# A change to a kernel

A Trainium2 kernel in raw Bass. Each change is traced through the code before it is run; then its result is given, and at the end why.

## The inputs

From the reference program:

~~~python
kernel_name = 'mk_gnn_resnorm_d4_gnn_r16_52c12a'
~~~

The reference program's inputs, by name, type and shape:

~~~text
x: float32 [6250, 32]
src: int32 [200000]
dst: int32 [200000]
edge_attr_16: float32 [200000, 16]
edge_attr_2: float32 [200000, 2]
edge_attr_32: float32 [200000, 32]
L0_gnn_eps: float32 [1]
L1_gnn_beta: float32 [1]
L2_gnn_weight: float32 [25, 32, 32]
L2_gnn_root_weight: float32 [32, 32]
L2_gnn_bias: float32 [32]
L3_gnn_edge_W: float32 [5, 16, 8]
L3_gnn_edge_b: float32 [5, 8]
L3_gnn_pre_W: float32 [5, 4, 24, 8]
L3_gnn_pre_b: float32 [5, 4, 8]
L3_gnn_post_W: float32 [5, 4, 32, 8]
L3_gnn_post_b: float32 [5, 4, 8]
L3_gnn_lin_W: float32 [5, 32, 32]
L3_gnn_lin_b: float32 [5, 32]
~~~

## The kernel

This version passes the check below. Parts that the changes do not touch are left out, as marked.

~~~python
from contextlib import ExitStack
import concourse.bass as bass
from concourse import mybir
F32 = mybir.dt.float32
I32 = mybir.dt.int32
BF16 = mybir.dt.bfloat16
F16 = mybir.dt.float16
ALU = mybir.AluOpType
ACT = mybir.ActivationFunctionType
AXX = mybir.AxisListType.X
NN = 6250
NC = 49
NP = 128 * NC
E = 200000
J = 1568
NE = 128 * J
C = 56
NCH = J // C
H = 14
NG = J // H
GR = 7
# ... lines 22 to 29 stand in the diff
C1 = 28
N1 = J // C1
class Chain:
    def __init__(self, sem):
        self.sem, self.n = sem, 0
    def up(self, instruction):
        self.n += 1
        return self.n
class Named:
    def __init__(self, make, tag, names, ended=()):
        self.sems, self.base = {}, {}
        free = list(ended)
        for n in names.split():
            self.sems[n], self.base[n] = free.pop(0) if free else (make(f"{tag}_{n}"), 0)
    def __getitem__(self, name):
        return self.sems[name]
    def at(self, name, value):
        return self.sems[name], self.base[name] + value
    def over(self, **ended):
        return [(self.sems[n], self.base[n] + v) for n, v in ended.items()]
def program(nc, x, src, dst, ea16, ea2, ea32, eps, beta, w2, root2, bias2,
            eW, eb, pW, pb, poW, pob, lW, lb, out):
    ctx = ExitStack()
    with ctx:
        ctx.enter_context(nc.allow_non_contiguous_dma(reason="small weights, flags and index rows"))
        def sem(name):
            return ctx.enter_context(nc.semaphore(name))
        def dram(name, shape, dt=F32):
            return nc.dram_tensor(name, shape, dt, kind="Internal").ap()
        def sb(st, name, shape, dt=F32):
            return st.enter_context(nc.sbuf_tensor(name, shape, dt))
        U = {"src": dram("U_src", [NE, 1], I32), "dst": dram("U_dst", [NE, 1], I32),
             "a2": dram("U_a2", [NE, 2]), "a16": dram("U_a16", [NE, 16]), "a32": dram("U_a32", [NE, 32])}
        R = dram("R", [NE, 52])
        KT = dram("KT", [J, 128], BF16)
        KG = dram("KG", [J, 128], F16)
        AT = dram("AT", [16 * J, 128])
        T0 = dram("T0", [NP, 32])
        T1 = dram("T1", [NP, 33])
        NH = dram("NH", [NP, 32])
        Y = dram("Y", [NP * 16, 128])
# ... lines 71 to 77 left out
        ps = [ctx.enter_context(nc.psum_tensor(f"ps{i}", [128, 512], F32)) for i in range(4)]
# ... lines 79 to 115 left out
        class Ones:
            def __init__(self, st_, tag, full):
# ... lines 118 to 121 left out
                if full:
                    self.AT = [sb(st_, tag + f"AT{i}", [128, H, 128]) for i in range(2)]
# ... lines 124 to 158 left out
        stb = sb(ctx, "stb", [128, 4, NC])
# ... lines 160 to 206 left out
        with ExitStack() as ph:
# ... lines 208 to 215 left out
            ev = sb(ph, "l1e", [128, C1])
# ... lines 217 to 229 left out
            bm = sb(ph, "bm", [128, 8])
            BO = sb(ph, "bo", [32, 5, 4, 32])
            LW = sb(ph, "lw", [32, 5, 32])
            LB_ = sb(ph, "lbb", [128, 5, 32])
            POB = sb(ph, "pobc", [32, 5])
        with ExitStack() as ph:
            w2s = sb(ph, "w2s", [32, 16, 4, 32])
            rt = sb(ph, "rt", [32, 32])
            bb = sb(ph, "bb", [128, 32])
            XT2 = sb(ph, "xt2", [32, NC * 128])
            Yb = [sb(ph, f"yb{i}", [128, 2048]) for i in range(2)]
            q_ti = sb(ph, "qti", [128, J], I32)
            q_kf = sb(ph, "qkf", [128, J])
            q_rk = sb(ph, "qrk", [128, J])
            q_lo = sb(ph, "qlo", [128, J])
            q_g = sb(ph, "qg", [128, J])
            q_lob = sb(ph, "qlob", [128, J], BF16)
            q_hib = sb(ph, "qhib", [128, J], BF16)
            q_ktb = [sb(ph, f"qktb{i}", [128, 128], F16) for i in range(2)]
            q_e = [sb(ph, f"qe{i}", [128, C * 16]) for i in range(2)]
            q_et = [sb(ph, f"qet{i}", [128, 7, 128]) for i in range(2)]
        early.close()
        with ExitStack() as ph:
            lasts = sb(ph, "lasts", [128, NC], I32)
            feqs = sb(ph, "feqs", [128, 1], I32)
            pes = sb(ph, "pes", [128, 4])
            cTs = sb(ph, "cTs", [64, 128])
            wTs = sb(ph, "wTs", [64, 128])
            ks = sb(ph, "m01s", [128, J])
            t4 = sb(ph, "t4", [128, J, 4], I32)
            kf2 = sb(ph, "kf2", [128, J])
            q2 = sb(ph, "q2", [128, J])
            pli2 = sb(ph, "pli2", [128, 1], I32)
            plf2 = sb(ph, "plf2", [128, 1])
            G2 = [sb(ph, f"l2g{i}", [128, C1, 4, 32]) for i in range(3)]
            P2 = sb(ph, "l2p", [128, C1, 4, 32])
            wt = sb(ph, "l2w", [128, C1, 4])
            on = sb(ph, "l2n", [128, C1, 2])
            O2 = [sb(ph, f"l2o{i}", [128, C1, 32]) for i in range(2)]
            F2 = Fix(ph, "f2")
        with ExitStack() as ph:
# ... lines 271 to 277 stand in the diff
            O3 = [sb(ph, f"l3o{i}", [128, C, 64]) for i in range(2)]
            Z, ZT = ([t_[:, :, :].rearrange("p a b -> p (a b)")[:, 896 * i:896 * i + 896].rearrange(
                "p (a b) -> p a b", b=128) for i in range(2)] for t_ in G3)
            XT = [OF[0][0:32, :, :].rearrange("p a b -> p (a b)")[:, 896 * i:896 * i + 896].rearrange(
                "p (a b) -> p a b", b=128) for i in range(2)]
            QN = OF[1][:, :, :].rearrange("p a b -> p (a b)")[:, 0:PG * PH * 32].rearrange("p (a b) -> p a b", b=32)
            QR = [O3[1][:, 0:50, :].rearrange("p a b -> p (a b)")[:, 1600 * i:1600 * i + 1600].rearrange(
                "p (a b) -> p a b", b=32) for i in range(2)]
# ... lines 286 to 292 stand in the diff
        s_const = sem("const_made")
        s_dst, s_src, s_x = sem("dst_loaded"), sem("src_loaded"), sem("x_loaded")
        s_a32, s_a16, s_a2 = sem("a32_loaded"), sem("a16_loaded"), sem("a2_loaded")
        s_pads, s_zeroed = sem("pad_rows_stored"), sem("starts_zeroed")
        od = Named(sem, "order", "vec keys sum")
        met, met_sort = sem("all_met"), sem("all_met_in_sort")
        RANK = ("split oh used cnted base first p_oh at m1 hist cs csr lk red lb0 lb1 rows_t rows_c rows_w0 rows_w1")
        ra, rb, rd = Named(sem, "sorted", RANK), Named(sem, "bysrc", RANK), Named(sem, "bydst", "oh used cnted base first")
        def ranked(r):
            return r.over(split=1, oh=NG, used=NG, cnted=2, base=1, first=1, p_oh=NG, at=NG, m1=NG, hist=J + 1, cs=J,
                          csr=J, lk=NG, red=2 * NG, lb0=8 * NG, lb1=8 * NG, rows_t=13, rows_c=13, rows_w0=112,
                          rows_w1=96)
        sk = Named(sem, "sortkeys", "keys vec")
        so = Named(sem, "reorder", "pl0 pl1 packed ql0 ql1 unpacked qs0 qs1", ranked(ra))
        ss = Named(sem, "scattered", "sc0 sc1")
        sg = Named(sem, "seg", "vec keys pe pt out")
        sh = Named(sem, "segsrc", "vec keys pe pt out", sg.over(vec=2, keys=32, pe=1, pt=2, out=1))
        s_srcs, s_xin = sem("srcs_here"), sem("x_here")
        vec = sem("vector_chain")
        f_ = Named(sem, "fix", "row lastT carry carryT new back")
        ngs = [sem(f"node_rows_{g}") for g in range(NGR)]
        s_np = sem("node_places")
        ln = Named(sem, "norm", "var root")
        z0 = Named(sem, "l0", "g0 g1 e0 e1 added relu mask scan lay o0 o1")
        z1 = Named(sem, "l1", "sq root tab hat tabd hatd g0 g1 g2 k0 starts s0 s1 fill score ev em prod scan o0 o1 "
                              "cells celld sent0 sent1 row lastT fa fea fb feb carry carryT ma mea fixed")
        w3 = Named(sem, "w3", "zero loaded mm made", rd.over(oh=NG, used=NG, cnted=2, base=1))
# ... lines 320 to 326 stand in the diff
                   + z1.over(root=2, tab=2, hat=1, tabd=16, hatd=16, s0=16 * 28, s1=16 * 28, fill=N1, score=2 * N1,
                             ev=N1, em=N1, prod=N1, scan=N1, o0=16 * 28, o1=16 * 28, cells=16, celld=512,
                             lastT=2, fa=1, fea=1, fb=1, feb=1, carry=2, carryT=2))
        def meet(e, k):
            e.sem_inc(met, 1)
            e.wait_ge(met, 5 * k + 5)
        def meet_sort(e, k):
            e.sem_inc(met_sort, 1)
            e.wait_ge(met_sort, 5 * k + 5)
        def consts_g(e):
            e.memset(ident[:, :], 0.0).then_inc(s_const, 1)
            e.wait_ge(s_const, 1)
            e.affine_select(out=ident[:, :], in_=ident[:, :], compare_op=ALU.not_equal, fill=1.0, base=0,
                            pattern=[[-1, 128]], channel_multiplier=1).then_inc(s_const, 1)
            e.memset(slt[:, :], 1.0).then_inc(s_const, 1)
            e.wait_ge(s_const, 3)
            e.affine_select(out=slt[:, :], in_=slt[:, :], compare_op=ALU.is_gt, fill=0.0, base=0,
                            pattern=[[1, 128]], channel_multiplier=-1).then_inc(s_const, 1)
            e.iota(ioti[:, :], [[1, 128]], base=0, channel_multiplier=0).then_inc(s_const, 1)
            e.iota(iotpi[:, :], [[0, 1]], base=0, channel_multiplier=1).then_inc(s_const, 1)
            e.iota(nodei[:, :], [[1, NC]], base=0, channel_multiplier=NC).then_inc(s_const, 1)
            e.memset(padi[:, :], NP - 1).then_inc(s_const, 1)
            e.memset(zer[:, :], 0.0).then_inc(s_const, 1)
        def consts_v(e, vc):
            e.wait_ge(s_const, 4)
            vc.up(e.tensor_copy(trib[:, :], slt[:, :]).then_inc(vec, 1))
            e.wait_ge(s_const, 5)
            vc.up(e.tensor_copy(iot[:, :], ioti[:, :]).then_inc(vec, 1))
            e.wait_ge(s_const, 6)
            vc.up(e.tensor_copy(iotp[:, :], iotpi[:, :]).then_inc(vec, 1))
            e.wait_ge(s_const, 7)
            vc.up(e.tensor_copy(nodef[:, :], nodei[:, :]).then_inc(vec, 1))
            vc.up(e.tensor_copy(iotP, ioti[:, :]).then_inc(vec, 1))
            a = vc.up(e.tensor_copy(triP, slt[:, :]).then_inc(vec, 1))
            e.wait_ge(vec, a)
        def flat(k):
            return U[k].rearrange("e f -> (e f)")
        def own(k, n):
            return flat(k)[0:E * U[k].shape[1]].rearrange("(a b) -> a b", a=n)
        def pad(k):
            f = U[k].shape[1]
# ... lines 368 to 456 left out
        def histogram_v(e, vc, r, b, lob, hib, cnt_t, first_t, bank, bank2):
            for g in range(NG):
                if g >= 2:
                    e.wait_ge(r["used"], g - 1)
                one_hots_v(e, b, g, lob, hib, r["oh"])
# ... lines 462 to 475 left out
        def histogram_t(e, r, b, bank, bank2):
            for g in range(NG):
                s = g % 2
                e.wait_ge(r["oh"], g + 1)
# ... lines 480 to 488 left out
        def places_v(e, vc, r, b, lob, hib, pos, lbanks):
            def sums(g):
                s = g % 2
                e.wait_ge(r["lk"], g + 1)
                for k in range(2):
# ... lines 494 to 497 left out
                    with nc.allow_low_precision(reason="integers under 2**24"):
                        e.tensor_reduce(pos[:, g * H + 7 * k:g * H + 7 * k + 7], b.pr[:, :, :], AXX,
                                        ALU.add).then_inc(r["red"], 1)
                    e.wait_ge(r["red"], 2 * g + k + 1)
            for g in range(NG):
# ... lines 503 to 505 left out
                e.tensor_scalar(b.AT[s][:, :, :], b.LB[s][:, :, :], iotp[:, 0:1], None,
# ... lines 507 to 523 left out
        def places_t(e, r, b, first_t, bank, lbanks):
# ... lines 525 to 527 left out
            for g in range(NG):
                s = g % 2
                e.wait_ge(r["p_oh"], g + 1)
                for j in range(H):
# ... lines 532 to 539 left out
                    if g >= 2:
                        e.wait_ge(r["red"], 2 * (g - 2) + j // 7 + 1)
                    e.matmul(ps[bk][:, o:o + NC], b.AT[s][:, j, :], b.Cs[:, i % 8, :], start=True, stop=False,
# ... lines 543 to 850 left out
        def layer0_g(e):
# ... lines 852 to 854 left out
            e.wait_ge(z0["o0"], 16 * (NCH // 2))
            e.wait_ge(z0["o1"], 16 * (NCH // 2))
# ... lines 857 to 861 left out
        def layer0_sp(e, src_steps):
            e.wait_ge(s_a32, 32)
            nothing = iter(())
            for c in range(NCH + 1):
# ... lines 866 to 872 left out
                if c:
                    e.wait_ge(z0["lay"], c)
                    e.dma_start(slots(W0, (c - 1) * C, C), O0[(c - 1) % 2][:, :, :]).then_inc(z0[f"o{(c - 1) % 2}"], 16)
        def layer0_t(e, src_steps, dst_steps):
# ... lines 877 to 880 left out
            e.wait_ge(z0["lay"], NCH)
            fix_t(e, F0, O0[(NCH - 1) % 2][:, C - 1, :], 32, 0)
        def layer0_s(e, src_steps):
            def lay(c):
                e.wait_ge(z0["scan"], c + 1)
                if c >= 2:
                    e.wait_ge(z0[f"o{c % 2}"], 16 * (c // 2))
                e.copy(O0[c % 2][:, :, :], OF0[:, :, 1:C + 1].rearrange("p f j -> p j f")).then_inc(z0["lay"], 1)
            nothing = iter(())
            for c in range(NCH):
                beside0(c, src_steps, nothing)
                if c:
                    lay(c - 1)
# ... lines 894 to 899 left out
            lay(NCH - 1)
            for g in range(NGR):
                layernorm_s(e, GR * g, GR * g + GR, g)
        def layer0_v(e, vc, src_steps, dst_steps):
            def scan(c):
                e.wait_ge(z0["mask"], c + 1)
                e.wait_ge(z0["relu"], c + 1)
                if c:
                    e.wait_ge(z0["lay"], c)
                    a_ = vc.up(e.tensor_copy(V0[:, :, 0], OF0[:, :, C]).then_inc(vec, 1))
                    e.wait_ge(vec, a_)
                e.tensor_tensor_scan(OF0.rearrange("p f j -> p (f j)"),
                                     MR0.rearrange("p f j -> p (f j)"),
                                     V0.rearrange("p f j -> p (f j)"), 0.0, ALU.mult,
                                     ALU.add).then_inc(z0["scan"], 1)
# ... lines 915 to 917 left out
            for c in range(NCH):
                s = c % 2
                beside0(c, src_steps, dst_steps)
                if c:
                    scan(c - 1)
                    e.wait_ge(z0["scan"], c)
# ... lines 924 to 928 left out
            scan(NCH - 1)
            e.wait_ge(z0["scan"], NCH)
# ... lines 931 to 933 left out
            tw = vc.up(e.tensor_scalar(stb[:, 2, 0:1], bcol[:, 0:1], 2.0, None, ALU.add).then_inc(vec, 1))
            e.wait_ge(vec, tw)
            for g in range(NGR):
                c0, c1 = GR * g, GR * g + GR
                e.wait_ge(ngs[g], 16 * GR)
                a = vc.up(e.scalar_tensor_tensor(out=nd[:, c0:c1, :], in0=X[:, c0:c1, :], scalar=stb[:, 2, 0:1],
# ... lines 940 to 947 left out
        def layer1_g(e):
# ... lines 949 to 965 left out
            e.wait_ge(rb["red"], 2 * NG)
            send(e, 0, 40)
            e.wait_ge(z1["o0"], 16 * (N1 // 2))
            e.wait_ge(z1["o1"], 16 * (N1 // 2))
# ... lines 970 to 978 left out
        def layer1_sp(e):
# ... lines 980 to 983 left out
            for c in range(N1):
# ... lines 985 to 990 left out
                e.wait_ge(z1["scan"], c + 1)
# ... lines 992 to 998 left out
        def layer1_t(e):
            last = O1[(N1 - 1) % 2]
            e.wait_ge(z1["scan"], N1)
# ... lines 1002 to 1007 left out
        def layer1_s(e):
            e.wait_ge(z1["root"], 1)
            e.activation(st[:, 0, :], st[:, 0, :], ACT.Sqrt).then_inc(z1["root"], 1)
            for c in range(N1):
                e.wait_ge(z1["score"], 2 * c + 1)
                e.activation(ev[:, :], ev[:, :], ACT.Exp).then_inc(z1["ev"], 1)
# ... lines 1014 to 1051 left out
        def layer1_v(e, vc):
# ... lines 1053 to 1068 left out
            for c in range(N1):
# ... lines 1070 to 1086 left out
                a = vc.up(e.tensor_reduce(ev[:, :], P1[:, :, 0:32], AXX, ALU.add).then_inc(vec, 1))
                e.wait_ge(vec, a)
                a = vc.up(e.tensor_tensor(ev[:, :], ev[:, :], G1[s3][:, :, 32], ALU.mult).then_inc(vec, 1))
                e.wait_ge(vec, a)
                a = vc.up(e.tensor_tensor_scan(M1[:, 1 + j0:1 + j0 + n], mneg[:, j0:j0 + n], ev[:, :],
                                               M1[:, j0:j0 + 1], ALU.add, ALU.max).then_inc(vec, 1))
                e.wait_ge(vec, a)
                e.tensor_tensor(ev[:, :], ev[:, :], M1[:, 1 + j0:1 + j0 + n], ALU.subtract).then_inc(z1["score"], 1)
# ... lines 1095 to 1103 left out
                e.wait_ge(z1["ev"], c + 1)
                e.tensor_tensor(P1[:, :, 0:32], G1[s3][:, :, 0:32], ev[:, :, None].to_broadcast([128, n, 32]),
                                ALU.mult).then_inc(z1["prod"], 1)
                a = vc.up(e.tensor_copy(P1[:, :, 32], ev[:, :]).then_inc(vec, 1))
                e.wait_ge(vec, a)
                if c:
                    e.wait_ge(z1["scan"], c)
# ... lines 1111 to 1113 left out
                i.then_inc(z1["scan"], 1)
                e.wait_ge(z1["scan"], c + 1)
# ... lines 1116 to 1159 left out
            for g in range(NGR):
                c0, c1 = GR * g, GR * g + GR
                e.wait_ge(ngs[g], 16 * GR * 2)
                a = vc.up(e.tensor_scalar(stb[:, 0, c0:c1], NB[:, c0:c1, 32], 1e-30, None, ALU.max).then_inc(vec, 1))
                e.wait_ge(vec, a)
                a = vc.up(e.reciprocal(stb[:, 0, c0:c1], stb[:, 0, c0:c1]).then_inc(vec, 1))
                e.wait_ge(vec, a)
                a = vc.up(e.tensor_tensor(nd[:, c0:c1, :], NB[:, c0:c1, 0:32],
                                          stb[:, 0, c0:c1, None].to_broadcast([128, GR, 32]),
# ... lines 1169 to 1195 left out
        def weights3_t(e):
            e.wait_ge(*w3.at("loaded", 16 * N3))
            for l in range(5):
                if l:
                    e.wait_ge(*w3.at("made", 4 * l))
                e.matmul(ps[0][:, 0:32], EWT[:, l, :], PC[:, l, :], start=True, stop=True).then_inc(w3["mm"], 1)
                e.matmul(ps[1][:, 0:32], EB[:, l:l + 1].to_broadcast([8, 128]), PC[:, l, :],
                         start=True, stop=True).then_inc(w3["mm"], 1)
                e.matmul(ps[2][:, 0:32], BO[:, l, :, :].rearrange("a b c -> a (b c)"), LW[:, l, :],
                         start=True, stop=True).then_inc(w3["mm"], 1)
                e.matmul(ps[3][:, 0:32], POB[:, l:l + 1].to_broadcast([32, 128]), LW[:, l, :],
                         start=True, stop=True).then_inc(w3["mm"], 1)
        def weights3_v(e, vc):
# ... lines 1209 to 1213 left out
            for l in range(5):
                e.wait_ge(*w3.at("mm", 4 * l + 1))
                e.tensor_tensor(WR[:, l, :, :], ps[0][:, None, 0:32].to_broadcast([128, 8, 32]),
                                bm[:, :, None].to_broadcast([128, 8, 32]), ALU.mult).then_inc(w3["made"], 1)
                e.wait_ge(*w3.at("mm", 4 * l + 2))
                e.tensor_tensor(C0[:, l, :], ps[1][:, 0:32], PB[:, l, :], ALU.add).then_inc(w3["made"], 1)
                e.wait_ge(*w3.at("mm", 4 * l + 3))
                e.tensor_copy(AO[:, l, :], ps[2][:, 0:32]).then_inc(w3["made"], 1)
                e.wait_ge(*w3.at("mm", 4 * l + 4))
# ... lines 1223 to 1229 left out
        def pick_keys_v(e, vc):
# ... lines 1231 to 1235 left out
            a = vc.up(e.tensor_scalar(q_g[:, :], q_hib[:, :], float(PH), None, ALU.is_ge).then_inc(vec, 1))
            for k in range(2, PG):
                e.wait_ge(vec, a)
                a = vc.up(e.scalar_tensor_tensor(out=q_g[:, :], in0=q_hib[:, :], scalar=float(PH * k), in1=q_g[:, :],
# ... lines 1240 to 1243 left out
            vc.up(e.scalar_tensor_tensor(out=hpb[:, :], in0=q_g[:, :], scalar=-float(PH), in1=q_hib[:, :],
# ... lines 1245 to 1248 left out
        def turn_sp(e):
            a16 = U["a16"].rearrange("(p j) f -> p (j f)", p=128)
            e.wait_ge(s_a16, 32)
            for c in range(NCH + 1):
# ... lines 1253 to 1256 left out
                if c:
                    e.wait_ge(kg["c"], 2 * c)
                    e.dma_start(AT.rearrange("(b r) p -> r b p", r=128)[:, 7 * (c - 1):7 * c, :],
                                q_et[(c - 1) % 2][:, :, :]).then_inc(kg[f"w{(c - 1) % 2}"], 16)
        def turn_t(e):
            for c in range(NCH):
                e.wait_ge(kg[f"e{c % 2}"], 16 * (c // 2 + 1))
                for k in range(7):
                    if c and k in (0, 4):
                        e.wait_ge(kg["c"], 2 * c - 1 + k // 4)
                    x_ = e.transpose(ps[k // 4][:, 128 * (k % 4):128 * (k % 4) + 128],
                                     q_e[c % 2][:, 128 * k:128 * k + 128], ident[:, :])
                    if k in (3, 6):
                        x_.then_inc(kg["t"], 1)
# ... lines 1271 to 1292 left out
        def layer2_t(e):
# ... lines 1294 to 1298 left out
            for c in range(NC):
                e.wait_ge(*z2.at("xtv", c + 1))
                for k in range(4):
                    if c:
                        e.wait_ge(*z2.at("evv" if k % 2 else "evs", 2 * (c - 1) + k // 2 + 1))
                    e.matmul(ps[2 + k][:, 0:512], XT2[:, c * 128:(c + 1) * 128],
                             w2s[:, 4 * k:4 * k + 4, :, :].rearrange("i a b o -> i (a b o)"),
                             start=True, stop=True).then_inc(z2["mm"], 1)
# ... lines 1307 to 1312 left out
        def layer2_s(e):
            for c in range(NC):
                for k in (0, 2):
                    e.wait_ge(*z2.at("mm", 4 * c + k + 1))
# ... lines 1317 to 1319 left out
        def layer2_v(e, vc):
# ... lines 1321 to 1324 left out
            for c in range(NC):
                for k in (1, 3):
                    e.wait_ge(*z2.at("mm", 4 * c + k + 1))
# ... lines 1328 to 1335 left out
        def edges2_sp(e):
# ... lines 1337 to 1340 left out
            for c in range(N1):
                s = c % 2
                e.wait_ge(*z2.at("scan", c + 1))
                e.dma_start(slots(W2, c * C1, C1), O2[s][:, :, :]).then_inc(z2[f"o{s}"], 16)
        def edges2_g(e):
# ... lines 1346 to 1356 left out
            e.wait_ge(*z2.at("o0", 16 * (N1 // 2)))
            e.wait_ge(*z2.at("o1", 16 * (N1 // 2)))
# ... lines 1359 to 1363 left out
        def edges2_t(e):
            segments_t(e, sh, pes)
            e.wait_ge(*z2.at("scan", N1))
# ... lines 1367 to 1371 left out
        def edges2_v(e, vc):
# ... lines 1373 to 1381 left out
            for c in range(N1):
# ... lines 1383 to 1402 left out
                if c:
                    e.wait_ge(*z2.at("scan", c))
# ... lines 1405 to 1407 left out
                i.then_inc(z2["scan"], 1)
            e.wait_ge(*z2.at("scan", N1))
            fix_v(e, vc, F2, 32, [(0, 32, False)], cTs, wTs, 1)
            a = vc.up(e.tensor_scalar(stb[:, 0, :], cs[:, :], 1.0, None, ALU.max).then_inc(vec, 1))
            e.wait_ge(vec, a)
            a = vc.up(e.reciprocal(stb[:, 0, :], stb[:, 0, :]).then_inc(vec, 1))
            e.wait_ge(vec, a)
            for g in range(NGR):
                c0, c1 = GR * g, GR * g + GR
                e.wait_ge(ngs[g], 16 * GR * 3)
                a = vc.up(e.tensor_tensor(nd[:, c0:c1, :], nd[:, c0:c1, :],
                                          stb[:, 0, c0:c1, None].to_broadcast([128, GR, 32]),
                                          ALU.mult).then_inc(vec, 1))
                e.wait_ge(vec, a)
                a = vc.up(e.tensor_tensor(nd[:, c0:c1, :], nd[:, c0:c1, :], RX[:, c0:c1, :], ALU.add).then_inc(vec, 1))
                e.wait_ge(vec, a)
                a = vc.up(e.tensor_tensor(nd[:, c0:c1, :], nd[:, c0:c1, :], X[:, c0:c1, :], ALU.add).then_inc(vec, 1))
                e.wait_ge(vec, a)
                layernorm_v(e, vc, nd, X, c0, c1, 2 * NGR + g, z1["sq"])
            e.wait_ge(z1["sq"], 3 * NGR)
        def layer3_g(e):
            for l in range(5):
                e.wait_ge(*z3.at("tq", 16 * NGR * (l + 1)))
                for c in range(NCH):
                    i = l * NCH + c
                    s = i % 2
                    if i >= 2:
                        e.wait_ge(*z3.at("add", 2 * (i - 1)))
                    for j in range(C - KP):
                        e.indirect_dma_start(G3[s][:, j, :], None, TQ, bass.IndirectOffsetOnAxis(
                            ap=srcs[:, c * C + j:c * C + j + 1], axis=0)).then_inc(z3[f"g{s}"], 16)
                e.wait_ge(*z3.at("o0", 16 * (l + 1) * NCH // 2))
                e.wait_ge(*z3.at("o1", 16 * (l + 1) * NCH // 2))
                fix_g_row(e, F3, W3, 64, feq, 2 + l)
                fix_g_back(e, F3, W3, 64, feq, 2 + l)
                node_gather_g(e, O3[0][:, 0:NC, :], W3, lastq)
        def layer3_sp(e):
            def products(l, g):
                e.wait_ge(*z3.at("qn", NGR * l + g + 1))
                e.dma_start(node_view(TQ)[:, GR * g:GR * g + GR, :], QN[:, GR * g:GR * g + GR, :]).then_inc(z3["tq"], 16)
            def keys(m):
                j = C * (m // NB3 % NCH) + C - KP + SB * (m % NB3)
                if m >= 2:
                    e.wait_ge(*z3.at("oh", m - 1))
# ... lines 1452 to 1462 stand in the diff
            keys(0)
            keys(1)
            load(0)
            for g in range(NGR):
                products(0, g)
# ... lines 1468 to 1475 stand in the diff
                    if c:
                        store(i - 1)
                store(l * NCH + NCH - 1)
                for g in range(NGR):
                    if l < 4:
                        products(l + 1, g)
                    else:
                        c0, c1 = GR * g, GR * g + GR
                        e.wait_ge(z1["sq"], 3 * NGR + g + 1)
                        ov = out[0:127 * NC, :].rearrange("(p c) f -> p c f", c=NC)
                        e.dma_start(ov[0:112, c0:c1, :], X[0:112, c0:c1, :]).then_inc(z3["out"], 16)
                        e.dma_start(ov[112:127, c0:c1, :], X[112:127, c0:c1, :]).then_inc(z3["out"], 16)
                        n1 = min(c1, NN - 127 * NC)
                        if n1 > c0:
                            e.dma_start(out[127 * NC + c0:127 * NC + n1, :].rearrange("(o c) f -> o c f", o=1),
                                        X[127:128, c0:n1, :]).then_inc(z3["out"], 16)
            outs = 2 * NGR + sum(1 for g in range(NGR) if min(GR * g + GR, NN - 127 * NC) > GR * g)
            e.wait_ge(*z3.at("out", 16 * outs))
        def layer3_t(e):
            def products(l, g):
                c0, s, k = GR * g, g % 2, NGR * l + g
                e.wait_ge(*z3.at("xc", k + 1))
                if k:
                    e.wait_ge(*z3.at("qn", k))
                    e.wait_ge(*z3.at("xts", 2 * k))
                for c in range(GR):
                    b = 3 + c // 4
                    i = e.transpose(ps[b][0:32, (c % 4) * 128:(c % 4) * 128 + 128], XC[:, c0 + c, :], ident[:, :])
                    if c == 3:
                        i.then_inc(z3["xt"], 1)
                i.then_inc(z3["xt"], 1)
                for c in range(GR):
                    if c in (0, 4):
# ... lines 1509 to 1532 stand in the diff
                products(0, g)
# ... lines 1534 to 1547 stand in the diff
                fix_t(e, F3, O3[(i - 1) % 2][:, C - 1, :], 64, 2 + l)
                e.wait_ge(*z3.at("red", KP * i))
                for g in range(NGR):
                    s, q = g % 2, NGR * l + g
                    e.wait_ge(*z3.at("z", q + 1))
                    if q:
                        e.wait_ge(*z3.at("zts", 2 * q))
                    for c in range(GR):
                        k = c // 4
                        m = e.transpose(ps[k][:, (c % 4) * 128:(c % 4) * 128 + 128], Z[s][:, c, :], ident[:, :])
                        if c == 3:
                            m.then_inc(z3["zt"], 1)
                    m.then_inc(z3["zt"], 1)
                    if q:
                        e.wait_ge(*z3.at("masks", q))
                    for c in range(GR):
                        if c in (0, 4):
                            e.wait_ge(*z3.at("zts", 2 * q + (1 if c == 0 else 2)))
                        m = e.matmul(ps[2][:, 32 * c:32 * c + 32], ZT[s][:, c, :], AO[:, l, :], start=True, stop=True)
                    m.then_inc(z3["nmm"], 1)
                    if l < 4:
                        products(l + 1, g)
        def layer3_s(e):
            def products(l, g):
                s, k = g % 2, NGR * l + g
                e.wait_ge(*z3.at("xt", 2 * k + 1))
                if k >= 2:
                    e.wait_ge(*z3.at("pq", k - 1))
                e.copy(XT[s][:, 0:4, :], ps[3][0:32, 0:512].rearrange("p (a b) -> p a b", a=4)).then_inc(z3["xts"], 1)
                e.wait_ge(*z3.at("xt", 2 * k + 2))
                e.copy(XT[s][:, 4:7, :], ps[4][0:32, 0:384].rearrange("p (a b) -> p a b", a=3)).then_inc(z3["xts"], 1)
            def masks(i, step):
                row = m01[:, None, i % NCH * C:(i % NCH + 1) * C].to_broadcast([128, 32, C])
                if i:
                    e.wait_ge(*z3.at("scan", 4 * (i - 1) + 2 * step + 2))
                if step:
                    e.activation(MR[1][:, :, 1:C + 1], row, ACT.Identity, bias=bigs[:, 1:2],
                                 scale=BIG).then_inc(z3["mr"], 1)
                else:
                    e.copy(MR[0][:, :, 1:C + 1], row).then_inc(z3["mr"], 1)
            def lay(i, step):
                e.wait_ge(*z3.at("scan", 4 * i + 2 * step + 2))
                if i >= 2 and step == 0:
                    e.wait_ge(*z3.at(f"o{i % 2}", 16 * (i // 2)))
                e.copy(O3[i % 2][:, :, 32 * step:32 * step + 32],
                       OF[step][:, :, 1:C + 1].rearrange("p f j -> p j f")).then_inc(z3["lay"], 1)
            for g in range(NGR):
                products(0, g)
            e.wait_ge(*z3.at("mr", 1))
            masks(0, 0)
            masks(0, 1)
            for l in range(5):
                for c in range(NCH):
                    i = l * NCH + c
                    if c:
                        for step in range(2):
                            lay(i - 1, step)
                            masks(i, step)
                    for d in range(4):
                        e.wait_ge(*z3.at("mm", 4 * i + d + 1))
                        if i and d == 0:
                            e.wait_ge(*z3.at("scan", 4 * i))
                        w = 16 if d < 3 else 8
                        e.copy(V3[:, :, 16 * d + 1:16 * d + w + 1].rearrange("p f j -> p j f"),
                               ps[3][:, 0:32 * w].rearrange("p (a b) -> p a b", b=32)).then_inc(z3["eev"], 1)
                i = (l + 1) * NCH - 1
                for step in range(2):
                    lay(i, step)
                    if l < 4:
                        masks(i + 1, step)
                for g in range(NGR):
                    s, q = g % 2, NGR * l + g
                    e.wait_ge(*z3.at("zt", 2 * q + 1))
                    if q >= 2:
                        e.wait_ge(*z3.at("nmm", q - 1))
                    e.copy(ZT[s][:, 0:4, :], ps[0][:, 0:512].rearrange("p (a b) -> p a b", a=4)).then_inc(z3["zts"], 1)
                    e.wait_ge(*z3.at("zt", 2 * q + 2))
                    e.copy(ZT[s][:, 4:7, :], ps[1][:, 0:384].rearrange("p (a b) -> p a b", a=3)).then_inc(z3["zts"], 1)
# ... lines 1626 to 1629 left out
        def layer3_v(e, vc):
            Zb = O3[0][:, 0:NC, :]
            def products(l, g):
# ... lines 1633 to 1636 left out
                if l:
                    e.wait_ge(*z3.at("tq", 16 * NGR * l))
                e.tensor_tensor(QN[:, c0:c0 + GR, :], pv[:, :, 32:64], C0[:, l, None, :].to_broadcast([128, GR, 32]),
                                ALU.add).then_inc(z3["qn"], 1)
            def parts(l):
                def by_group(t_):
                    return t_.rearrange("p (g h) f -> p g f h", g=PG)
                z_ = vc.up(e.memset(QN[:, NC:PG * PH, :], 0.0).then_inc(vec, 1))
                e.wait_ge(vec, z_)
                e.wait_ge(*z3.at("qn", NGR * (l + 1)))
                if l:
                    e.wait_ge(*z3.at("pk", KP * l * NCH))
# ... lines 1649 to 1658 left out
                e.tensor_copy(QS[:, :, :, 2, :], by_group(QR[1])).then_inc(z3["parts"], 1)
            def one_hots(m, groups):
                if m == NB3 * ALL3:
                    return
                if groups[0] == 0:
                    e.wait_ge(*z3.at(f"kb{m % 2}", 16 * (m // 2 + 1)))
                    if m >= 2:
                        e.wait_ge(*z3.at("pk", SB * (m - 1)))
                for g in groups:
                    x_ = e.tensor_scalar(OH[m % 2][:, g, :], KB[m % 2][:, :], ramp[:, g:g + 1], None, ALU.is_equal)
                if groups[-1] == PG - 1:
                    x_.then_inc(z3["oh"], 1)
            def by_h(r):
                e.wait_ge(*z3.at("pk", r + 1))
                e.tensor_tensor(PT[r % 3][:, :, :], ps[r % 3][:, 0:480].rearrange("p (a h) -> p a h", h=PH),
                                M5[r // KP % 2][:, r % KP, None, :].to_broadcast([128, 96, PH]),
                                ALU.mult).then_inc(z3["ev"], 1)
            def together(r):
                e.wait_ge(*z3.at("ev", r + 1))
                e.tensor_reduce(G3[r // KP % 2][:, C - KP + r % KP, :], PT[r % 3][:, :, :].rearrange(
                    "p (f s) h -> p f (s h)", s=3), AXX, ALU.add).then_inc(z3["red"], 1)
            def add(i, d):
                if d == 0:
                    e.wait_ge(*z3.at("red", KP * (i + 1)))
                    e.wait_ge(*z3.at(f"g{i % 2}", 16 * (C - KP) * (i // 2 + 1)))
                    e.wait_ge(*z3.at("eev", 4 * i + 4))
# ... lines 1685 to 1687 left out
            def lead(i, step):
                if i:
                    e.wait_ge(*z3.at("scan", 4 * i + 2 * step))
# ... lines 1691 to 1694 left out
                e.wait_ge(vec, a_)
                e.wait_ge(*z3.at("add", 2 * i + 2))
                e.wait_ge(*z3.at("mr", 2 * i + step + 2))
                if i:
                    e.wait_ge(*z3.at("lay", 2 * i + step - 1))
            def scan(i, step, half):
                op0, op1 = ((ALU.mult, ALU.add), (ALU.add, ALU.max))[step]
                f0 = 16 * half
                if half == 0:
                    lead(i, step)
                x0, x1 = (C + 1) * f0, (C + 1) * (f0 + 16)
                e.tensor_tensor_scan(OF[step][:, :, :].rearrange("p f j -> p (f j)")[:, x0:x1],
                                     MR[step][:, :, :].rearrange("p f j -> p (f j)")[:, x0:x1],
                                     psv[:, x0:x1], 0.0, op0, op1).then_inc(z3["scan"], 1)
            def which(i):
                j0 = i % NCH * C + C - KP
                if i >= 2:
                    e.wait_ge(*z3.at("ev", KP * (i - 1)))
                e.tensor_tensor(M5[i % 2][:, :, :], hpb[:, j0:j0 + KP, None].to_broadcast([128, KP, PH]),
                                iot[:, None, 0:PH].to_broadcast([128, KP, PH]), ALU.is_equal).then_inc(z3["m5"], 1)
            a = vc.up(e.memset(MR[0][:, :, 0], 0.0).then_inc(vec, 1))
            b = vc.up(e.memset(MR[1][:, :, 0], -BIG).then_inc(vec, 1))
            vc.up(e.memset(bigs[:, 1:2], -BIG).then_inc(vec, 1))
            e.wait_ge(vec, vc.n)
            e.sem_inc(z3["mr"], 1)
            for g in range(NGR):
                c0 = GR * g
                e.tensor_copy(XC[:, c0:c0 + GR, :], X[:, c0:c0 + GR, :]).then_inc(z3["xc"], 1)
            one_hots(0, range(PG))
            which(0)
            for g in range(NGR):
                products(0, g)
            for l in range(5):
                parts(l)
                for c in range(NCH):
                    i = l * NCH + c
                    for k in range(KP):
                        r = KP * i + k
                        if k == 0:
                            e.wait_ge(*z3.at("m5", i + 1))
                        by_h(r)
                        if k:
                            together(r - 1)
                        one_hots(r // SB + 1, (k % SB,))
                        if c and k in (2, 4):
                            add(i - 1, k // 4)
                        if c and k in (6, 8, 11, 13):
                            scan(i - 1, k // 11, int(k in (8, 13)))
                        if k == 16 and i + 1 < ALL3:
                            which(i + 1)
                    together(KP * i + KP - 1)
                i = (l + 1) * NCH - 1
                for d in range(2):
                    add(i, d)
                for step in range(2):
                    scan(i, step, 0)
                    scan(i, step, 1)
                e.wait_ge(*z3.at("scan", 4 * i + 4))
                e.wait_ge(*z3.at("lay", 2 * i + 2))
                fix_v(e, vc, F3, 64, [(0, 32, False), (32, 64, True)], contT, wT, 2 + l)
                for g in range(NGR):
                    c0, c1, s, q = GR * g, GR * g + GR, g % 2, NGR * l + g
                    w, zs = [128, GR, 32], Z[s]
                    if q >= 2:
                        e.wait_ge(*z3.at("zt", 2 * (q - 1)))
                    vc.up(e.tensor_copy(zs[:, :, 0:32], XC[:, c0:c1, :]).then_inc(vec, 1))
                    a = vc.up(e.tensor_tensor(nd[:, c0:c1, :], PN[:, c0:c1, :], cnt[:, c0:c1, None].to_broadcast(w),
                                              ALU.mult).then_inc(vec, 1))
                    e.wait_ge(ngs[g], 16 * GR * (4 + l))
                    b = vc.up(e.tensor_tensor(nd2[:, c0:c1, :], PN[:, c0:c1, :], Zb[:, c0:c1, 32:64],
                                              ALU.add).then_inc(vec, 1))
                    e.wait_ge(vec, b)
                    vc.up(e.tensor_tensor(zs[:, :, 64:96], Zb[:, c0:c1, 0:32], nd[:, c0:c1, :],
                                          ALU.add).then_inc(vec, 1))
                    b = vc.up(e.tensor_tensor(zs[:, :, 96:128], nd2[:, c0:c1, :], has[:, c0:c1, None].to_broadcast(w),
                                              ALU.mult).then_inc(vec, 1))
                    e.wait_ge(vec, b)
                    e.tensor_tensor(zs[:, :, 32:64], zs[:, :, 64:96], rc[:, c0:c1, None].to_broadcast(w),
                                    ALU.mult).then_inc(z3["z"], 1)
                    e.wait_ge(*z3.at("nmm", q + 1))
                    e.tensor_tensor(nd[:, c0:c1, :], ps[2][:, 0:32 * GR].rearrange("p (a b) -> p a b", b=32),
                                    CO[:, l, None, :].to_broadcast(w), ALU.add).then_inc(z3["masks"], 1)
                    e.wait_ge(*z3.at("masks", q + 1))
                    if l < 4:
                        e.tensor_scalar(XC[:, c0:c1, :], nd[:, c0:c1, :], 0.0, None, ALU.max).then_inc(z3["xc"], 1)
                        products(l + 1, g)
                    else:
                        a = vc.up(e.tensor_scalar(XC[:, c0:c1, :], nd[:, c0:c1, :], 0.0, None,
                                                  ALU.max).then_inc(vec, 1))
                        e.wait_ge(vec, a)
                        a = vc.up(e.tensor_tensor(nd[:, c0:c1, :], XC[:, c0:c1, :], X[:, c0:c1, :],
                                                  ALU.add).then_inc(vec, 1))
# ... lines 1787 to 1880 left out
        def tensor(e):
# ... lines 1882 to 1903 left out
            e.wait_ge(*z2.at("mm", 4 * NC))
# ... lines 1905 to 1952 left out
~~~

## The check

Each version is built for the chip and then run in the instruction-level simulator with its race detector on. The run must end, and the outputs must be finite and agree with the reference within bounds. A version can fail by a data race, a semaphore race, a deadlock, NaN or inf, wrong values, a read of memory that it has not written, or a refusal by the build. The simulator fills memory that was never written with NaN and refuses most reads of bytes that still belong to an earlier tile.

## Change 1, to the kernel above

~~~diff
--- before.py
+++ after.py
@@ -22,8 +22,8 @@
 NGR = NC // GR
 PG = 10
 PH = 5
-KP = 20
-SB = 10
+KP = 18
+SB = 9
 NB3 = KP // SB
 ALL3 = 5 * NCH
 BIG = 3.0e38
@@ -271,7 +271,7 @@
             XC = sb(ph, "xc", [128, NC, 32])
             PN = RX
             G3 = [sb(ph, f"l3g{i}", [128, C, 32]) for i in range(2)]
-            ET = [sb(ph, f"l3t{i}", [128, 7, 128]) for i in range(2)]
+            ET = sb(ph, "l3t", [128, 7, 128])
             V3 = psv[:, 0:32 * (C + 1)].rearrange("p (f j) -> p f j", j=C + 1)
             OF = [sb(ph, f"l3of{i}", [128, 32, C + 1]) for i in range(2)]
             MR = [sb(ph, f"l3mr{i}", [128, 32, C + 1], BF16) for i in range(2)]
@@ -286,7 +286,8 @@
             QS = sb(ph, "qs", [128, PG, 32, 3, PH], BF16)
             KB = [sb(ph, f"kb{i}", [128, SB * 128], F16) for i in range(2)]
             OH = [sb(ph, f"oh{i}", [128, PG, SB * 128], BF16) for i in range(2)]
-            M5 = [stb[:, :, :].rearrange("p a b -> p (a b)")[:, 50 * i:50 * i + 50].bitcast(BF16).rearrange(
+            M5 = [stb[:, :, :].rearrange("p a b -> p (a b)")[:, 49 * i:49 * i + KP * PH // 2].bitcast(
+                BF16).rearrange(
                 "p (a b) -> p a b", b=PH) for i in range(2)]
             PT = [sb(ph, f"pt{i}", [128, 32 * 3, PH]) for i in range(3)]
             F3 = Fix(ph, "f3", OF[0][:, :, :].rearrange("p a b -> p (a b)"))
@@ -320,7 +321,7 @@
         z2 = Named(sem, "l2", "g0 g1 g2 w xt xtv mm evs evv y0 y1 rmm rx t4 prod scan o0 o1",
                    z1.over(g0=16 * C1 * 19, g1=16 * C1 * 19, g2=16 * C1 * 18) + ranked(rb))
         kg = Named(sem, "pickkeys", "split rows_t rows_c rows_w0 rows_w1 e0 e1 t c w0 w1")
-        z3 = Named(sem, "l3", "g0 g1 e0 e1 oh ev red m5 add scan lay o0 o1 kb0 kb1 tq out qn parts pk mm eev mr z zt zts "
+        z3 = Named(sem, "l3", "g0 g1 e oh ev red m5 add scan lay o0 o1 kb0 kb1 tq out qn parts pk mm eev mr z zt zts "
                               "nmm masks xc xt xts pq",
                    z0.over(g0=16 * C * 14, g1=16 * C * 14, e0=16 * 14, e1=16 * 14, added=NCH, relu=NCH, mask=NCH, scan=NCH,
                            lay=NCH, o0=16 * 14, o1=16 * 14)
@@ -1452,11 +1453,10 @@
                 e.dma_start(KB[m % 2][:, :], KG[j:j + SB, :].rearrange("(o j) p -> o (j p)", o=1).to_broadcast(
                     [128, 128 * SB])).then_inc(z3[f"kb{m % 2}"], 16)
             def load(i):
-                if i >= 2:
-                    e.wait_ge(*z3.at("mm", 4 * (i - 1)))
+                if i:
+                    e.wait_ge(*z3.at("mm", 4 * i))
                 b = 7 * (i % NCH)
-                e.dma_start(ET[i % 2][:, :, :], AT.rearrange("(b r) p -> r b p", r=128)[:, b:b + 7, :]).then_inc(
-                    z3[f"e{i % 2}"], 16)
+                e.dma_start(ET[:, :, :], AT.rearrange("(b r) p -> r b p", r=128)[:, b:b + 7, :]).then_inc(z3["e"], 16)
             def store(i):
                 e.wait_ge(*z3.at("lay", 2 * i + 2))
                 e.dma_start(slots(W3, i % NCH * C, C), O3[i % 2][:, :, :]).then_inc(z3[f"o{i % 2}"], 16)
@@ -1468,8 +1468,8 @@
             for l in range(5):
                 for c in range(NCH):
                     i = l * NCH + c
-                    if i + 1 < ALL3:
-                        load(i + 1)
+                    if i:
+                        load(i)
                     for b in range(NB3):
                         if NB3 * i + b + 2 < NB3 * ALL3:
                             keys(NB3 * i + b + 2)
@@ -1509,24 +1509,20 @@
                         e.wait_ge(*z3.at("xts", 2 * k + (1 if c == 0 else 2)))
                     i = e.matmul(ps[5][:, 64 * c:64 * c + 64], XT[s][:, c, :], BPQ[:, l, :], start=True, stop=True)
                 i.then_inc(z3["pq"], 1)
-            def pick(r):
-                m, c = r // SB, r % SB
-                if c == 0:
-                    e.wait_ge(*z3.at("oh", m + 1))
-                if r >= 3:
-                    e.wait_ge(*z3.at("red", r - 2))
+            def pick(i, k):
+                if k % SB == 0:
+                    e.wait_ge(*z3.at("oh", i * NB3 + k // SB + 1))
+                e.wait_ge(*z3.at("red", i * KP + k - 2))
                 for g in range(PG):
-                    x_ = e.matmul(ps[r % 3][:, 0:480], OH[m % 2][:, g, 128 * c:128 * c + 128],
+                    x_ = e.matmul(ps[k % 3][:, 0:480], OH[k // SB][:, g, 128 * (k % SB):128 * (k % SB) + 128],
                                   QS[:, g, :, :, :].rearrange("p f s h -> p (f s h)"), start=g == 0, stop=g == PG - 1)
                 x_.then_inc(z3["pk"], 1)
             def mix(l, i, d):
-                m = 4 * i + d
                 if d == 0:
-                    e.wait_ge(*z3.at(f"e{i % 2}", 16 * (i // 2 + 1)))
-                if m:
-                    e.wait_ge(*z3.at("eev", m))
+                    e.wait_ge(*z3.at("e", i * 16 + 16))
+                e.wait_ge(*z3.at("eev", i * 4 + d))
                 for k in range(2 * d, min(2 * d + 2, 7)):
-                    x_ = e.matmul(ps[3][:, 256 * (k % 2):256 * (k % 2) + 256], ET[i % 2][:, k, :],
+                    x_ = e.matmul(ps[3][:, 256 * (k % 2):256 * (k % 2) + 256], ET[:, k, :],
                                   WR[:, l, :, :].rearrange("p a b -> p (a b)"), start=True, stop=True)
                 x_.then_inc(z3["mm"], 1)
             for g in range(NGR):
@@ -1534,14 +1530,13 @@
             for l in range(5):
                 e.wait_ge(*z3.at("xts", 2 * NGR * (l + 1)))
                 e.wait_ge(*z3.at("qn", NGR * (l + 1)))
-                for c in range(NCH):
-                    i = l * NCH + c
-                    if c == 0:
-                        e.wait_ge(*z3.at("parts", l + 1))
+                e.wait_ge(*z3.at("parts", l + 1))
+                with nc.Fori(l * NCH, (l + 1) * NCH, engines=[e.engine], hint_back_edge=True,
+                             head_slot={e.engine: 0}) as i:
                     for k in range(KP):
-                        pick(KP * i + k)
-                        if k in (10, 15, 17, 19):
-                            mix(l, i, (10, 15, 17, 19).index(k))
+                        pick(i, k)
+                        if k in (10, 13, 15, 17):
+                            mix(l, i, (10, 13, 15, 17).index(k))
                 i = (l + 1) * NCH
                 e.wait_ge(*z3.at("lay", 2 * i))
                 e.wait_ge(*z3.at("eev", 4 * i))
~~~

### Trace

1. The hunks in order, contents only.
- Constants: `KP` 20 to 18, `SB` 10 to 9. `NB3 = KP // SB` stays 2 and `PG = 10`, `PH = 5` are untouched.
- `ET`: two `[128, 7, 128]` SBUF buffers become one.
- `M5`: two bf16 views in `stb`, now at fp32 offset 49*i and `KP * PH // 2` long.
- `z3`: the names `e0 e1` become `e`, so every later name takes another inherited semaphore.
- `load`: the wait on `mm` becomes 4*i when i is nonzero; the increment goes to `z3["e"]`.
- SP loop: `load(i)` at trip i instead of `load(i + 1)`.
- `pick`, `mix`: `pick`'s arguments become i and k; the guards `if r >= 3` and `if m` go; `pick`'s buffers are indexed by k.
- TensorE trips become `nc.Fori`; `mix` runs after k = 10, 13, 15, 17.

2. M5 view. 18 * 5 / 2 = 45 fp32 words, giving 90 bf16, which splits as 18 by 5. The slots cover words 0..44 and 49..93 of 196. They are disjoint and each starts on a word. `which` writes them as `[128, KP, PH]`, and `by_h` reads `r % KP` up to 17. Shapes agree.

3. ET with one buffer. `load(0)` has no reader ahead of it. `load(1)` waits `mm` 4, which the fourth mix of trip 0 raises after its last read of ET; `load(139)` waits 556, the count after trip 138. The reader waits `e` at 16*i + 16, and the next load cannot be issued before those mixes are complete, so increments of two loads never mix. The overwrite is ordered.

4. Removed guards. At i = 0, k = 0 the `red` wait asks for base - 2. In the new name list `red` is the sixth name, and the sixth entry of `z0.over` is `relu=NCH`, base 28, so the value asked is 26. `eev` at i = 0, d = 0 asks for exactly its base. Neither asks for something outside what was already reached by that semaphore's earlier owner, so dropping the guards blocks nothing.

5. PSUM bank and OH slot by k. `r % 3` with r = 18*i + k equals `k % 3`, since 18 is divisible by 3. `m % 2` with m = 2*i + k // 9 equals `k // 9`, so `OH[k // SB]` is right. `red` at r - 2 means the reduce of r - 3 has finished, and the matching `ev` read of that bank came before it. The matmul output is 480 fp32 columns, inside one 512-word bank as the Trainium skill's PSUM page requires. Mix uses `ps[3]`, 512 columns in two halves, as before.

6. Keys. `j = C * (...) + C - KP + SB * (m % NB3)` gives 38 and 47 for chunk 0; nine rows each end at 56. `KB` is 9 * 128 wide and the broadcast is `128 * SB`. Gathers run over 38 columns and `together` fills 38..55. All 56 columns of G3 get a writer.

7. VectorE schedule against KP = 18. `add` is at k = 2 and 4, `scan` at 6, 8, 11, 13, `which` at 16, all below 18. None of those calls drops out.

8. Does the one-hot production still complete when SB is 9? The call is `one_hots(r // SB + 1, (k % SB,))`, and the diff leaves it alone. `one_hots` builds exactly the groups named, and increments only under `if groups[-1] == PG - 1:`, that is for group 9. The starting call `one_hots(0, range(PG))` covers 0..9 and raises `oh` to 1 above base. In the loop, k = 0..8 gives m = 1 with groups 0..8; k = 9..17 gives m = 2 with groups 0..8. Under SB = 10 the value `k % SB` reached 9; under SB = 9 its maximum is 8. Group 9 of `OH[1]` is never written, and `oh` never passes 1.

9. Could another line raise `oh`? In `layer3_v` the whole trip body is printed, from `by_h(r)` to `together(KP * i + KP - 1)`, and it has no other `one_hots` call. The increment sits only in `one_hots`. Among printed lines nothing else raises `z3["oh"]`.

10. Run forward. TensorE, i = 0: k = 0 waits `oh` 1, already met. Picks 0..8 read `OH[0]`, all ten groups of which were written by the starting call, and raise `pk` to 9. At k = 9, `k % SB == 0`, and the wait is `oh` at 0*2 + 1 + 1 = 2. The value is 1. VectorE completes `by_h(0)`..`by_h(8)`, the reduces up to r = 7 and `one_hots(1, (8,))`, then `by_h(9)` waits `pk` 10, which only pick 9 raises. SP passes `keys(2)` (needs `oh` 1) and stops in `keys(3)`, which needs `oh` 2. ScalarE stops at `mm` 1, because the first mix comes after k = 10. Nobody is left to move.

11. Is something else met before that point? The unwritten group 9 would be read as the last matmul of pick 9, but the `oh` wait stands in front of it. The first ET read is at k = 10, never reached. Up to pick 8 the added accesses are ordered by steps 2 to 6. ET and the one-hot buffers only shrink, so space is no concern. The register-valued waits in `nc.Fori` are plain sums of i and constants; whether the builder takes them is not decided by printed lines, and nothing printed speaks against it.

12. Weighing. The single-buffer ET and the removed guards hold. The tie between SB and PG, needed for the last one-hot group, is broken on every schedule at the first layer-3 chunk: TensorE awaits `oh` 2, VectorE awaits `pk` 10. The expected outcome is a hang, ahead of any wrong value from the missing group.

Verdict before the run: it deadlocks (chance of passing: 3 in 100).

### Result

The version deadlocked.

~~~text
DeadlockException: Deadlock detected!
simulate(): machine quiescent with 15 timeline(s) still parked — deadlock:
  The program has branches, so an instruction said to be still to come may never run.
  Core 0: SP is stuck at I-1896 (DMACopy, kernel.py:1453): l0_e1 (Sem190) is 225 and must be >= 226. Everything found on this core that adds to it ha
~~~

## Trying a fix

Step 8 found this fault. `z3["oh"]` inherits `l0_e1` at base 224, so 225 is the starting `oh` of 1 and 226 is the `oh` 2 awaited in SP's `keys(3)`, as step 10 has it. The last call of each round must also build group 9.

~~~diff
--- before.py
+++ after.py
@@ -1731,5 +1731,5 @@
                         if k:
                             together(r - 1)
-                        one_hots(r // SB + 1, (k % SB,))
+                        one_hots(r // SB + 1, range(k % SB, PG if k % SB == SB - 1 else k % SB + 1))
                         if c and k in (2, 4):
                             add(i - 1, k // 4)
~~~

At k = 8 and k = 17 the call now builds groups 8 and 9, so every one-hot buffer is complete and `oh` rises once per round. The first-group waits on `kb` and `pk` remain. Mix after k = 13 needs the scan that follows `by_h(13)`, which pick 13 permits. The remaining risk is a hidden fault in the register-valued waits of `nc.Fori`, in the shifted inherited semaphores or in left-out lines; it looks small. Chance of passing: 86 in 100.

The patched version passed the check.

The patched version passed, which bears out the missing group 9 as the fault and shows that no second one stopped the run; it was not run on a chip. The patch cures: the step with `k % SB` = 8 builds groups 8 and 9, so `OH` is complete and `oh` rises once per block. It keeps the whole change and adds no wait. It gives up only the even spread, since that step carries two groups.

## Why change 1 failed

The rule is in `one_hots`: it builds exactly the groups it is handed and raises `oh` only under `if groups[-1] == PG - 1:`. The groups handed over for one block must therefore cover all `PG` of them and end with the last. Before the change `SB = 10` equalled `PG`, so `(k % SB,)` met that by itself; `SB = 9` broke it. The rule comes from the code, and the runs confirm it. A chip would hang too, as no instruction that can still run raises `oh` past 1; not run.

The trace in hindsight. Step 8 decided it, and step 10 named the stop that was reported. The recount of the bases in step 4 (28 - 2 = 26), the M5 words (0..44, 49..93), the ET wait (4 * 139 = 556) and the key rows (38, 47, ending at 56) agrees with the code. The doubt in step 11, whether the builder takes waits computed from the `nc.Fori` value, is settled for the build and the simulator: the patched version was built and passed with them.

To carry over. When a block size changes, check every loop that spreads a fixed number of pieces, here `PG` groups, over the block's steps, and whether the piece that carries the semaphore increment is still produced.
